# A change to a kernel

A Trainium2 kernel in raw Bass for eight cores. Each change is traced through the code before it is run; then its result is given, and at the end why.

## The inputs

From the reference program:

~~~python
kernel_name = 'mk_seq_preln_d1_jaxref_r4_5c32e5'
_drawn_inputs = setup_inputs
def setup_inputs(seed: int=0):
    np.random.seed(seed)
    _w = jnp.asarray
    def _L0_attn_setup():
        import jax, jax.numpy as jnp
        import numpy as np
        B, T, D, C = (4, 2048, 256, 64)
        key = jax.random.key(seed)
        k1, k2, k3 = jax.random.split(key, 3)
        out = jax.random.normal(k1, (B, T, D), jnp.float32)
        W_write = jax.random.normal(k2, (D, D), jnp.float32) / np.float32(np.sqrt(D))
        W_read = jax.random.normal(k3, (D, D), jnp.float32) / np.float32(np.sqrt(D))
        decay = jnp.float32(4.6)
        log_alpha = jnp.log(jnp.float32(0.03))
        return {'out': out, 'W_write': W_write, 'W_read': W_read, 'decay': decay, 'log_alpha': log_alpha}
    _L0_attn_in = _L0_attn_setup()
    def _L0_ffn_setup():
        import jax, jax.numpy as jnp
        import numpy as np
        HID = 256
        INTER = 1024
        RDIM = 128
        HEADS = 4
        NUM_EXPERTS = 4096
        NUM_KEYS = 128
        TOPK = 8
        B, T = (2, 512)
        key = jax.random.key(seed)
        ks = jax.random.split(key, 8)
        s = lambda fan_in: 1.0 / np.sqrt(fan_in)
        return {'hidden_states': jax.random.normal(ks[0], (B, T, HID), jnp.float32), 'Wq': jax.random.normal(ks[1], (HEADS * RDIM, HID), jnp.float32) * s(HID), 'keys': jax.random.normal(ks[2], (HEADS, NUM_KEYS, 2, RDIM // 2), jnp.float32) * s(RDIM // 2), 'down_embed': jax.random.normal(ks[3], (NUM_EXPERTS, HID), jnp.float32) * 0.02, 'up_embed': jax.random.normal(ks[4], (NUM_EXPERTS, HID), jnp.float32) * 0.02, 'Wg': jax.random.normal(ks[5], (INTER, HID), jnp.float32) * s(HID), 'Wu': jax.random.normal(ks[6], (INTER, HID), jnp.float32) * s(HID), 'Wd': jax.random.normal(ks[7], (HID, INTER), jnp.float32) * s(INTER)}
    _L0_ffn_in = _L0_ffn_setup()
    _d = {'L0_attn_out': _L0_attn_in['out'], 'L0_attn_W_write': _L0_attn_in['W_write'], 'L0_attn_W_read': _L0_attn_in['W_read'], 'L0_attn_decay': _L0_attn_in['decay'], 'L0_attn_log_alpha': _L0_attn_in['log_alpha'], 'L0_ffn_Wq': _L0_ffn_in['Wq'], 'L0_ffn_keys': _L0_ffn_in['keys'], 'L0_ffn_down_embed': _L0_ffn_in['down_embed'], 'L0_ffn_up_embed': _L0_ffn_in['up_embed'], 'L0_ffn_Wg': _L0_ffn_in['Wg'], 'L0_ffn_Wu': _L0_ffn_in['Wu'], 'L0_ffn_Wd': _L0_ffn_in['Wd']}
    _x0 = _d['L0_attn_out']
    _d['L0_attn_out'] = jax.random.normal(jax.random.fold_in(jax.random.key(seed), 1), (8, 512, 256), dtype=_x0.dtype)
    del _x0
    return _d
def setup_inputs(seed=0):
    import zlib
    import numpy as np
    out = dict(_drawn_inputs(seed))
    spreads = {}
    factors = {'L0_ffn_Wq': 8.0, 'L0_ffn_keys': 8.0, 'L0_ffn_down_embed': 8.0, 'L0_ffn_up_embed': 8.0}
    for name, (base, spread) in spreads.items():
        noise = np.random.default_rng([zlib.crc32(name.encode()), seed]).standard_normal(out[name].shape)
        drawn = base * np.exp(spread * noise) if base else spread * noise
        out[name] = jnp.asarray(drawn.astype(out[name].dtype))
    for name, factor in factors.items():
        out[name] = (out[name] * factor).astype(out[name].dtype)
    return out
~~~

## The kernel

This version passes the check below. Parts that the changes do not touch are left out, as marked.

~~~python
from contextlib import ExitStack
import concourse.bass as bass
from concourse import mybir
ALU = mybir.AluOpType
ACT = mybir.ActivationFunctionType
F32, F16, BF16, I32, U32 = mybir.dt.float32, mybir.dt.float16, mybir.dt.bfloat16, mybir.dt.int32, mybir.dt.uint32
AX_X = mybir.AxisListType.X
NCORES = 8
P = 128
T, D = 512, 256
NQ = T // P
KC = D // P
INTER = 1024
NIC = INTER // P
# ... lines 15 to 17 left out
NI = NE // P
# ... lines 19 to 26 left out
NDOWN = NPIECE // 2
BLOCKS = NI // NDOWN
NCHUNK = 4
CHUNK = P // NCHUNK
# ... lines 31 to 33 left out
def dense_kernel(nc, x, wwrite, wreadT, scalars, wq, keys, down, up, wg, wu, wd,
                 ident_d, diffs_d, causal_d, iota_d, rank_d, umask_d, out):
    ctx = ExitStack()
    with ctx:
        def sbuf(name, cols, dt=F32):
            return ctx.enter_context(nc.sbuf_tensor(name, [P, cols], dt))
        sems = {}
        def sem(name):
            if name not in sems:
                sems[name] = ctx.enter_context(nc.semaphore(name))
            return sems[name]
# ... lines 45 to 47 left out
            def take(self, n, dt=F32):
                words = n if dt in (F32, I32, U32) else n // 2
                v = self.whole[:, self.at:self.at + words]
                self.at += words
                assert self.at <= self.whole.shape[1], self.at
                return v if dt == F32 else v.bitcast(dt)
        embs = sbuf("embs", NPIECE * PIECE)
        raw_emb = embs[:, :]
        parts = embs[:, :].bitcast(F16).rearrange("p (m s c) -> p m s c", m=NPIECE, s=2)
        def down_w(s, k, i):
            at = k * BLOCKS * P + (i % BLOCKS) * P
            return parts[:, i // BLOCKS, s, at:at + P]
        def up_w(s, i):
            at = (i % BLOCKS) * D
            return parts[:, NDOWN + i // BLOCKS, s, at:at + D]
# ... lines 63 to 72 left out
        zone = sbuf("zone", NI * T)
        silu_z = zone[:, :].rearrange("p (i t) -> p i t", i=NI)
        s = Region(zone)
        raw_gu = s.take(2 * KC * INTER)
        raw_wd = s.take(NIC * D)
# ... lines 78 to 85 left out
        h_s = s.take(2 * NIC * T, F16).rearrange("p (s c t) -> p s c t", s=2, c=NIC)
        wd_s = s.take(2 * NIC * D, F16).rearrange("p (s c d) -> p s c d", s=2, c=NIC)
        gate = s.take(2 * T).rearrange("p (n t) -> p n t", n=2)
        h32 = s.take(3 * T).rearrange("p (n t) -> p n t", n=3)
        one_hot = sbuf("one_hot", 6144)
# ... lines 91 to 101 left out
            return a_sb[:, n, :, at:at + NI]
        late = sbuf("late", 5 * KC * INTER // 2)
        wgu_s = late[:, 0:4 * KC * INTER // 2].bitcast(F16).rearrange("p (s g k n) -> p s g k n", s=2, g=2, k=KC)
        s = Region(late)
        g32 = s.take(2 * QUARTER * P)
        xperm = s.take(NCHUNK * D).rearrange("p (c d) -> p c d", c=NCHUNK)
        P_LATE = s.at
        p_late = [s.take(NI // 2 * QUARTER * NQ).rearrange("p (i t) -> p i t", i=NI // 2) for _ in range(4)]
        NSCALED = 3
        VECTOR_SCALED = 8
        scaled_sb = sbuf("scaled", NSCALED * PIECE)
# ... lines 113 to 119 stand in the diff
        p_late += [x1[:, 2 * n:2 * n + 2].rearrange("p q d -> p (q d)").rearrange("p (i t) -> p i t", i=NI // 2) for n in range(2)]
        top = s.take(2 * NQ * HEADS * TOPK).rearrange("p (g q h k) -> p g q h k", g=2, q=NQ, h=HEADS)
        topi = s.take(2 * NQ * HEADS * TOPK, U32).rearrange("p (g q h k) -> p g q h k", g=2, q=NQ, h=HEADS)
        comb = s.take(HEADS * 64).rearrange("p (h a b) -> p h a b", h=HEADS, a=TOPK)
        best = s.take(NQ * PICKS).rearrange("p (q h k) -> p q h k", q=NQ, h=HEADS)
        besti = s.take(NQ * PICKS, U32)
        rank_of = [s.take(NQ * PICKS, U32) for _ in range(2)]
        pick = [v.bitcast(F32) for v in rank_of]
        topf = s.take(2 * NQ * HEADS * TOPK).rearrange("p (g c r) -> p g c r", g=2, r=8)
        past = s.take(NQ * PICKS)
        esub = s.take(NQ * PICKS)
        esum = s.take(NQ * HEADS)
        table = s.take(3 * NQ * PICKS).rearrange("p (n c) -> p n c", n=3)
        tab16 = s.take(4 * P, F16).rearrange("p (n t) -> p n t", n=4)
        hit_i = s.take(BUILD * NI, F16).rearrange("p (g i) -> p g i", g=BUILD)
        hit_p = s.take(2 * BUILD * NI, F16).rearrange("p (s g i) -> p s g i", s=2, g=BUILD)
        stats = s.take(NQ * 6).rearrange("p (q n) -> p q n", q=NQ)
        mv = s.take(NQ * 2).rearrange("p (q n) -> p q n", q=NQ)
        half_var, std, r0, r1, step, shift = (s.take(NQ) for _ in range(6))
        ident = s.take(P)
        iota = s.take(P, F16)
        rank = s.take(TOPK)
# ... lines 142 to 147 stand in the diff
        PAIR = (0, 4, 6, 2)
        SCORE_BANK = (4, 5, 0, 1)
        FOLD_BANK = (6, 7, 0, 1)
        WARM_UP = 11
        ACT_FROM, ACT_MASKS = 5, 2
# ... lines 153 to 158 stand in the diff
        mx, mxr, pw, rp, ws = (10 * n for n in range(5))
        SIM_OUT, GATE_IN, H_SCALE, MLP_OUT, Z_IN0, Z_IN, PROB, EXP_OUT = range(50, 58)
        DEC, LA, NEG, POS, NAB, EXPN, LNN, LOGG, ALPHA, EPSILON = range(60, 70)
        SQUARES = 72
        UNUSED = 80
        def weight_parts(m):
            return (kf_s[:, m].rearrange("p k n -> p (k n)"), wgu_s[:, m, 0].rearrange("p k n -> p (k n)"),
# ... lines 166 to 171 stand in the diff
        EXP_AFTER = 3
        DOWN_PIECE_AFTER = (0, 2, 3, 7, 9, 11, 13)
        UP_SQUARES_AFTER = (7, 7, 9)
        KEEP_AFTER = (17, 18, 21, 22, 26, 27)
        EARLY = 6
        ITEMS = [(n // 4, n % 4, range(0, NI // 2)) for n in range(EARLY)]
        ITEMS += [(0, n, range(NI // 2 + h * NI // 4, NI // 2 + (h + 1) * NI // 4)) for h in range(2) for n in range(4)]
        ITEMS += [(1, n, range(0, NI)) for n in (2, 3)] + [(1, n, range(NI // 2, NI)) for n in (0, 1)]
        THIRD, LAST_CUT, WHOLE, ALL_WHOLE = EARLY, EARLY + 4, EARLY + 8, len(ITEMS)
        ITEMS += [(c, e, range(0, NI)) for c in range(2, NCHUNK) for e in range(4)]
        BUILD_AFTER = (ALL_WHOLE - 1, ALL_WHOLE + 1, ALL_WHOLE + 3)
# ... lines 183 to 200 left out
        def g_ready(engine, c, first):
            k = {0: 3, NI // 2: THIRD + 3, 3 * NI // 4: LAST_CUT + 3}[first] if c == 0 else ALL_WHOLE + 4 * c - 5
# ... lines 203 to 208 left out
        def _(sp):
            sp.dma_start(xin[:, 0:2], x.rearrange("(q t) d -> t q d", t=P)[:, 0:2]).then_inc(sem("x_in0"), 16)
            sp.dma_start(col(DEC, 2), scalars).then_inc(sem("scal_in"), 16)
            for dst, src in ((ident, ident_d), (ww_sb, wwrite.rearrange("(k p) d -> p k d", p=P)),
                             (wr_sb, wreadT.rearrange("(k p) d -> p k d", p=P))):
                sp.dma_start(dst, src).then_inc(sem("mat_in"), 16)
# ... lines 215 to 223 left out
            for dst, src in ((iota, iota_d), (rank, rank_d), (umask, umask_d)):
                sp.dma_start(dst, src).then_inc(sem("const_in"), 16)
# ... lines 226 to 229 left out
            sp.wait_ge(sem("gu_full"), NIC)
# ... lines 231 to 238 left out
        def _(pe):
            def three(dst, stat, mov, ks=KC):
                n = 0
                for k in range(ks):
                    for s, m in HALVES:
                        last = pe.matmul(dst, stat(s, k), mov(m, k), start=(n == 0), stop=(n == 3 * ks - 1))
                        n += 1
                return last
            pe.wait_ge(sem("warm"), 1)
            for _ in range(WARM_UP):
                pe.matmul(bank(3), warm[:, 0:P], warm[:, P:], start=True, stop=True)
            def fold_attention(ec):
                pe.wait_ge(sem("mat_in"), 48)
                for k in range(KC):
                    last = pe.matmul(bank(2)[:, ec * D:(ec + 1) * D], ww_sb[:, k, ec * P:(ec + 1) * P], wr_sb[:, k, :],
                                     start=(k == 0), stop=(k == KC - 1))
                last.then_inc(sem("wc_full"), 1)
            def fold_keys(dc):
                for n in range(2):
                    for g in range(4):
                        last = pe.matmul(bank(FOLD_BANK[2 * dc + n])[:, g * NK:(g + 1) * NK],
                                         wq_sb[:, 4 * n + g, dc * P:(dc + 1) * P], keys_sb[:, 4 * n + g, :], start=True, stop=True)
                    last.then_inc(sem("kf_full"), 1)
            def transposed(dst, src, half, done):
                for q in (2 * half, 2 * half + 1):
                    for kc in range(KC):
                        at = (2 * kc + q % 2) * P
                        last = pe.transpose(dst[:, at:at + P], src[:, q, kc * P:(kc + 1) * P], ident)
                last.then_inc(sem(done), 1)
            fold_attention(0)
            pe.wait_ge(sem("xhat_first"), 1)
            transposed(bank(0), xhat, 0, "t1_full")
            pe.wait_ge(sem("xhat_second"), 1)
            transposed(bank(1), xhat, 1, "t1_full")
# ... lines 273 to 275 left out
            for s in range(NQ):
                for k in range(KC):
                    last = pe.matmul(bank(SCORE_BANK[s])[:, 0:T - P * s], xT[:, k, s * P:(s + 1) * P], xT[:, k, 1 + s * P:1 + T],
# ... lines 279 to 281 left out
            for n in range(2):
                for q in (2 * n, 2 * n + 1):
                    for k in range(KC):
                        last = pe.matmul(bank(2 + n)[:, (q % 2) * D:(q % 2 + 1) * D], xT[:, k, 1 + q * P:1 + (q + 1) * P],
                                         wc[:, k, :], start=(k == 0), stop=(k == KC - 1))
                last.then_inc(sem("v_full"), 1)
            def reads(n):
                pe.wait_ge(sem("v_out"), n + 1)
                for q in (2 * n, 2 * n + 1):
                    pe.wait_ge(sem("att"), q + 1)
                    for s in range(q + 1):
# ... lines 293 to 298 stand in the diff
                transposed(bank(2 + half), x2n, half, "t2_full")
            def similarities(q, n):
                pe.wait_ge(sem("x2_hi"), q // 2 + 1)
                for s, m in HALVES:
                    if (s, m) == (1, 0):
                        pe.wait_ge(sem("x2_lo"), KC * (q // 2 + 1))
                    for k in range(KC):
                        last = pe.matmul(bank(PAIR[q] + n), x2s[:, s, k].rearrange("p (t q) -> p q t", q=NQ)[:, q],
                                         kf_s[:, m, k, n * 512:(n + 1) * 512], start=((s, m, k) == (0, 0, 0)),
# ... lines 308 to 313 stand in the diff
            pe.wait_ge(sem("att"), NQ)
            fold_keys(1)
            reads(1)
            second_transpose(0)
            pe.wait_ge(sem("kf_lo"), 2 * KC)
            similarities(0, 0)
# ... lines 320 to 328 stand in the diff
                if c < 4:
                    pe.wait_ge(sem("sim_out"), 2 * c + 2)
                else:
                    pe.wait_ge(sem("mlp_free"), c - 3)
                for g in range(2):
                    if c == 0:
                        pe.wait_ge(sem(("gate_lo", "up_lo")[g]), 1)
                    if c == NIC // 2:
                        pe.wait_ge(sem("up_lo"), 2)
                    last = three(bank(PAIR[c % 4] + g), lambda s, k: wgu_s[:, s, g, k, c * P:(c + 1) * P],
# ... lines 339 to 350 stand in the diff
                for n in (2 * half, 2 * half + 1):
                    last = three(bank(DOWN_BANK + half)[:, (n % 2) * D:(n % 2 + 1) * D], lambda s, c: h_s[:, s, c, n * P:(n + 1) * P],
                                 lambda s, c: wd_s[:, s, c, :], ks=NIC)
                last.then_inc(sem("down_full"), 1)
            def tables():
                pe.wait_ge(sem("indices"), 1)
                pe.wait_ge(sem("probs"), 1)
                for m in range(3):
                    last = pe.transpose(bank(TABLE_BANK)[:, m * P:(m + 1) * P], table[:, m, :], ident)
                last.then_inc(sem("tab_full"), 1)
            def scatter(n):
# ... lines 362 to 373 left out
                for t in range(QUARTER):
                    g = (n % 2) * QUARTER + t
                    for part in range(2):
                        last = pe.matmul(bank(4 + 2 * (n % 2) + t // 4)[:, (t % 4) * P:(t % 4 + 1) * P],
# ... lines 378 to 380 left out
            def up_proj(c, blocks):
                if blocks[0] == 0 or (c == 0 and blocks[0] >= NI // 2):
                    g_ready(pe, c, blocks[0])
                if blocks[0] == 0 and c >= 2:
                    pe.wait_ge(sem("fin"), c - 1)
                for i in blocks:
                    if c == 0 and i % BLOCKS == 0:
                        pe.wait_ge(sem("emb_lo"), NDOWN + i // BLOCKS + 1)
                    for m, w in HALVES:
                        last = pe.matmul(bank(UP_BANK[c % 2])[:, 0:D], g_s[:, c % 2, m, i, :], up_w(w, i),
                                         start=(i == 0 and (m, w) == HALVES[0]), stop=(i == NI - 1 and (m, w) == HALVES[-1]))
                if blocks[-1] == NI - 1:
# ... lines 393 to 398 stand in the diff
                    mlp_down(DOWN_AFTER.index(i))
                for n, at in enumerate(SCATTER_AFTER):
                    if i == at:
                        scatter(n)
            pe.wait_ge(sem("z_out"), NI - 1)
            scattered = len(SCATTER_AFTER)
            for n in range(NQUARTER):
                c, e = n // 4, n % 4
                up_proj(c, range(e * NI // 4, (e + 1) * NI // 4))
                for _ in range(SCATTERS_AFTER_UP[n] if n < len(SCATTERS_AFTER_UP) else 1):
                    if scattered < NQUARTER:
# ... lines 410 to 412 left out
        def _(act):
            def copy(dst, src, scale=1.0):
                return act.activation(dst, src, ACT.Copy, scale=scale)
# ... lines 416 to 421 left out
            def normalised(norm, n, dst, src, tiles, done):
                act.wait_ge(sem(norm + "_scale"), n + 1)
                for q in tiles:
                    last = act.activation(dst[:, q], src[:, q], ACT.Identity, bias=shift[:, q:q + 1], scale=r1[:, q:q + 1])
                last.then_inc(sem(done), 1)
# ... lines 427 to 439 left out
            act.activation(decay_tab, diffs, ACT.Exp, scale=col(LOGG)).then_inc(sem("decay_exp"), 1)
            def squares(n, src, into):
                if n >= 2:
                    act.wait_ge(sem("squares"), n)
                act.activation(squared[n][0:src.shape[0]], src, ACT.Square, accum_out=into).then_inc(sem("squares"), 1)
            act.wait_ge(sem("wc_full"), 2)
            copy(wc.rearrange("p k d -> p (k d)"), bank(2), col(ALPHA)).then_inc(sem("wc"), 1)
            act.wait_ge(sem("max_zero"), 1)
            act.wait_ge(sem("wq_in"), 16)
            squares(0, wq_sb.rearrange("p g d -> p (g d)"), col(mx + WQ)[0:HALF])
# ... lines 450 to 452 left out
            for n in range(2):
                act.wait_ge(sem("v_full"), n + 1)
                copy(v_sb[:, 2 * n:2 * n + 2].rearrange("p q d -> p (q d)"), bank(2 + n)).then_inc(sem("v_out"), 1)
            def kf_hi(n):
                act.wait_ge(sem("kf_full"), n + 1)
                copy(kf_s[:, 0, n // 2, n % 2 * 512:(n % 2 + 1) * 512], bank(FOLD_BANK[n]), col(ws + KF)).then_inc(sem("kf_hi"), 1)
            def x2_hi(half):
                act.wait_ge(sem("t2_full"), half + 1)
                copy(x2s[:, 0].rearrange("p k (t q) -> p k q t", q=NQ)[:, :, 2 * half:2 * half + 2],
                     bank(2 + half).rearrange("p (k q t) -> p k q t", k=KC, q=2), X_SCALE).then_inc(sem("x2_hi"), 1)
            act.wait_ge(sem("wd_in"), 16)
            squares(1, raw_wd, col(mx + WD_))
            def table_squares(n):
                act.wait_ge(sem(f"dn_in{n}" if n < 4 else f"upw_in{n - 4}"), 16)
                squares(2 + n, raw_emb[:, n * LOOK:(n + 1) * LOOK], col(SQUARES + n) if n else col(mx + DN0))
# ... lines 468 to 477 left out
            load_table(ACT.Silu, 3)
            normalised("ln2", 1, x2n, x1, (3,), "x2n_second")
            x2_hi(1)
            act.wait_ge(sem("w_scales"), 1)
            copy(gate_hi, raw_gu[:, 0:KC * INTER], col(ws + WG)).then_inc(sem("gate_hi"), 1)
            act.wait_ge(sem("up_scaled"), 1)
            copy(up_hi, raw_up).then_inc(sem("up_hi"), 1)
            def sim_out(q):
                for n in range(2):
                    act.wait_ge(sem("sim_full"), 2 * q + n + 1)
                    copy(sim[:, q, 4 * n:4 * n + 4].rearrange("p g k -> p (g k)"), bank(PAIR[q] + n),
                         col(SIM_OUT)).then_inc(sem("sim_out"), 1)
            def silu_gate(c):
                act.wait_ge(sem("gu_full"), c + 1)
                if c >= 2:
                    act.wait_ge(sem("mlp_free"), c - 1)
                act.activation(gate[:, c % 2], bank(PAIR[c % 4]), ACT.Silu, scale=col(GATE_IN)).then_inc(sem("gate"), 1)
            def h_hi(c):
                act.wait_ge(sem("mlp_free"), c + 1)
                copy(h_s[:, 0, c], h32[:, c % 3]).then_inc(sem("h_hi"), 1)
            def emb_hi(m):
                if m < VECTOR_SCALED:
                    act.wait_ge(sem("dn_scales"), 1 if m < 2 else 2)
                    if m >= NSCALED:
                        act.wait_ge(sem("emb_lo"), m - NSCALED + 1)
                    copy(scaled[:, m % NSCALED], raw_emb[:, m * PIECE:(m + 1) * PIECE], col(ws + (DN0 if m < 2 else DN))).then_inc(sem("dn_scaled"), 1)
                    act.wait_ge(sem("dn_scaled"), m + 1)
                else:
                    act.wait_ge(sem("scaled"), m - VECTOR_SCALED + 1)
# ... lines 507 to 513 stand in the diff
                    act.wait_ge(sem("perm_in"), 16 * NCHUNK * NQ)
                copy(p_late[n], bank(4 + 2 * (n % 2), 2).rearrange("p (t i) -> p i t", i=NI)[:, NI // 2:]).then_inc(sem("p_late"), 1)
            def g_hi(k):
                act.wait_ge(sem("g32"), k + 1)
                if k == 0:
                    act.wait_ge(sem("z_full"), NI // 2)
                if k == 4:
                    act.wait_ge(sem("z_full"), 3 * NI // 4)
                if k == WHOLE:
                    act.wait_ge(sem("z_full"), NI)
                if ITEMS[k][0] >= 2:
# ... lines 525 to 533 left out
            for c in range(1, NIC):
# ... lines 535 to 540 left out
            h_hi(NIC - 1)
# ... lines 542 to 544 left out
            for i in range(NI):
# ... lines 546 to 548 left out
                if i == TABLES_AFTER:
                    act.wait_ge(sem("tab_full"), 1)
                    copy(tab16[:, 0:2], bank(TABLE_BANK)[:, 0:2 * P].rearrange("p (n t) -> p n t", n=2)).then_inc(sem("tab_ij"), 1)
                    copy(tab16[:, 2], bank(TABLE_BANK)[:, 2 * P:3 * P], P_SCALE).then_inc(sem("tab_hi"), 1)
                if i in DOWN_PIECE_AFTER:
                    emb_hi(1 + DOWN_PIECE_AFTER.index(i))
                if i == EXP_AFTER:
                    act.wait_ge(sem("esub"), 1)
                    act.activation(esub, esub, ACT.Exp).then_inc(sem("exped"), 1)
                    load_table(ACT.Silu, 4)
# ... lines 559 to 578 left out
        def _(dve):
            def chained(name, between=()):
                count = [0]
                between = list(between)
                def link(ins):
                    count[0] += 1
                    ins.then_inc(sem(name), 1)
                    if between:
                        between.pop(0)()
                    dve.wait_ge(sem(name), count[0])
                return link
            def split(dst, src, scale, hi):
                return dve.scalar_tensor_tensor(dst, src, scale, hi, ALU.mult, ALU.subtract)
            def step_past():
                dve.sem_inc(sem("dve_steps"), 1)
            def moments(src, tiles):
                for q in tiles:
                    last = dve.bn_stats(stats[:, q], src[:, q])
                return last
            def norm_scale(norm, n, tiles, link, left):
# ... lines 599 to 603 left out
                dve.wait_ge(sem(norm + "_var"), n + 1)
                link(dve.tensor_scalar(half_var[:, part], mv[:, part, 1], EPS, -0.5, ALU.add, ALU.mult))
                dve.wait_ge(sem(norm + "_std"), n + 1)
                link(dve.reciprocal(r0[:, part], std[:, part]))
                link(dve.tensor_tensor(step[:, part], r0[:, part], r0[:, part], ALU.mult))
                link(dve.tensor_tensor(step[:, part], step[:, part], half_var[:, part], ALU.mult))
                link(dve.scalar_tensor_tensor(r1[:, part], step[:, part], 1.5, r0[:, part], ALU.add, ALU.mult))
                dve.scalar_tensor_tensor(shift[:, part], mv[:, part, 0], -1.0, r1[:, part], ALU.mult, ALU.mult).then_inc(sem(norm + "_scale"), 1)
            def normalise(dst, src, tiles, done):
                for q in tiles:
                    last = dve.tensor_scalar(dst[:, q], src[:, q], mv[:, q, 0:1], r1[:, q:q + 1], ALU.subtract, ALU.mult)
# ... lines 615 to 636 stand in the diff
                dve.scalar_tensor_tensor(col(LOGG), col(POS), -1.0, col(LNN), ALU.mult, ALU.subtract).then_inc(sem("log_gamma"), 1)
            dve.memset(warm, 0.0).then_inc(sem("warm"), 1)
# ... lines 639 to 644 stand in the diff
                if q % 2 == 0:
                    dve.wait_ge(sem(f"x_in{q // 2}"), 16)
                moments(xin, (q,)).then_inc(sem("ln1_stats"), 1)
            for q in range(NQ - 1):
                dve.wait_ge(sem("ln1_stats"), q + 1)
                aggregate(q)
            dve.wait_ge(sem("ln1_stats"), NQ)
            norm_scale("ln1", 0, range(NQ), chained("ln1_chain"), (3,))
            normalise(xhat, xin, (0, 1), "xhat_first")
            dve.wait_ge(sem("scal_in"), 16)
            dve.tensor_scalar(col(NEG), col(DEC), -1.0, None, ALU.mult).then_inc(sem("scal_chain"), 1)
# ... lines 656 to 658 left out
            for n in range(2):
                dve.wait_ge(sem("t1_full"), n + 1)
                dve.tensor_copy(xT[:, :, 1 + n * T // 2:1 + (n + 1) * T // 2],
                                bank(n).rearrange("p (k t) -> p k t", k=KC)).then_inc(sem("xT"), 1)
            def masked(s):
                dve.wait_ge(sem("s_full"), s + 1)
                dve.tensor_tensor(att[s], bank(SCORE_BANK[s])[:, 0:T - P * s], decay_tab[:, 0:T - P * s], ALU.mult).then_inc(sem("att"), 1)
            log_gamma()
            dve.wait_ge(sem("key_in"), 16)
            dve.wait_ge(sem("max_zero"), 1)
            dve.tensor_reduce(col(mx + KEY)[0:HALF], keys_sb.rearrange("p g k -> p (g k)"), AX_X, ALU.max, apply_absolute_value=True).then_inc(sem("key_max"), 1)
            dve.wait_ge(sem("gate_in"), 16)
            largest(mx + WG, raw_gu[:, 0:KC * INTER], "w_max")
# ... lines 672 to 678 stand in the diff
            dve.wait_ge(sem("kf_chain"), 1)
            dve.tensor_scalar(col(pw + WQ), col(mxr + WQ), 2.0 ** 64, 2.0 ** -48, ALU.mult, ALU.max).then_inc(sem("kf_chain"), 1)
            dve.wait_ge(sem("kf_chain"), 2)
            dve.tensor_scalar(col(pw + KEY), col(mxr + KEY), 2.0 ** -48, 2.0 * HALF, ALU.max, ALU.mult).then_inc(sem("kf_chain"), 1)
            dve.wait_ge(sem("kf_chain"), 4)
            dve.tensor_tensor(col(pw + KF), col(pw + WQ), col(pw + KEY), ALU.mult).then_inc(sem("kf_chain"), 1)
            dve.wait_ge(sem("kf_chain"), 5)
            dve.reciprocal(col(rp + KF), col(pw + KF)).then_inc(sem("kf_chain"), 1)
            dve.tensor_scalar(col(SIM_OUT), col(pw + KF), 1.0 / (X_SCALE * W_SCALE), None, ALU.mult).then_inc(sem("sim_scale"), 1)
            dve.wait_ge(sem("kf_chain"), 6)
            dve.tensor_scalar(col(ws + KF), col(rp + KF), W_SCALE, None, ALU.mult).then_inc(sem("kf_scales"), 1)
            dve.wait_ge(sem("up_in"), 16)
            largest(mx + WU, raw_gu[:, KC * INTER:], "w_max")
# ... lines 692 to 695 left out
            def kf_low(n):
                at = slice(n % 2 * 512, (n % 2 + 1) * 512)
                dve.wait_ge(sem("kf_hi"), n + 1)
                split(kf_s[:, 1, n // 2, at], bank(FOLD_BANK[n]), col(ws + KF), kf_s[:, 0, n // 2, at]).then_inc(sem("kf_lo"), 1)
            def x2_low(half):
                dve.wait_ge(sem("x2_hi"), half + 1)
                for k in range(KC):
                    hi, lo = (x2s[:, m, k].rearrange("p (t q) -> p q t", q=NQ)[:, 2 * half:2 * half + 2] for m in range(2))
                    split(lo, bank(2 + half)[:, 2 * k * P:2 * (k + 1) * P].rearrange("p (q t) -> p q t", q=2), X_SCALE,
                          hi).then_inc(sem("x2_lo"), 1)
            def down_step(n):
                def run():
                    if n:
# ... lines 709 to 715 stand in the diff
                dve.tensor_tensor(x1[:, 2 * n:2 * n + 2].rearrange("p q d -> p (q d)"), bank(4 + n),
                                  xin[:, 2 * n:2 * n + 2].rearrange("p q d -> p (q d)"), ALU.add).then_inc(sem("x1"), 1)
                dve.wait_ge(sem("x1"), n + 1)
            def second_norm(n):
                link = chained(f"ln2_chain{n}")
                link(moments(x1, (2 * n, 2 * n + 1)))
                norm_scale("ln2", n, (2 * n, 2 * n + 1), link, (2 * n, 2 * n + 1))
                normalise(x2n, x1, (2 * n,), "x2n_first")
            after_attention(0)
            second_norm(0)
            for m in (0, 2, 1, 3):
                kf_low(m)
            after_attention(1)
# ... lines 729 to 736 stand in the diff
            link(dve.tensor_scalar(col(Z_IN0), col(pw + DN0), 1.0 / (X_SCALE * W_SCALE), None, ALU.mult))
            dve.sem_inc(sem("w_scales"), 1)
            dve.sem_inc(sem("dn_scales"), 1)
            x2_low(1)
            raw_up = raw_gu[:, KC * INTER:]
            dve.tensor_scalar(raw_up, raw_up, col(ws + WU), None, ALU.mult).then_inc(sem("up_scaled"), 1)
            dve.tensor_scalar(raw_wd, raw_wd, col(ws + WD_), None, ALU.mult).then_inc(sem("down_scaled"), 1)
            def top8_halves(q):
                dve.wait_ge(sem("sim_out"), 2 * q + 2)
                if q:
                    dve.wait_ge(sem("topped"), q)
# ... lines 748 to 771 left out
            def hidden(c):
# ... lines 773 to 775 left out
                dve.scalar_tensor_tensor(h32[:, c % 3], bank(PAIR[c % 4] + 1), col(H_SCALE), gate[:, c % 2],
                                         ALU.mult, ALU.mult).then_inc(sem("mlp_free"), 1)
# ... lines 778 to 804 left out
            def softmax():
                link = chained("softmax_chain")
                dve.wait_ge(sem("exped"), 1)
                e3 = esub.rearrange("p (g k) -> p g k", k=8)
                link(dve.tensor_reduce(esum, e3, AX_X, ALU.add))
                link(dve.reciprocal(esum, esum))
                dve.tensor_tensor(table[:, 2, :].rearrange("p (g k) -> p g k", k=8), e3,
                                  esum.unsqueeze(2).to_broadcast([P, NQ * HEADS, 8]), ALU.mult).then_inc(sem("probs"), 1)
            def add_mlp(half):
                dve.wait_ge(sem("down_full"), half + 1)
                dve.wait_ge(sem("perm_in"), 16 * NCHUNK * NQ)
                for n in (2 * half, 2 * half + 1):
                    last = dve.scalar_tensor_tensor(xperm[:, n], bank(DOWN_BANK + half)[:, (n % 2) * D:(n % 2 + 1) * D], col(MLP_OUT),
# ... lines 818 to 841 left out
            def product(k):
# ... lines 843 to 850 left out
                if k == 0:
                    dve.wait_ge(sem("z_out"), NI // 2)
                if k == THIRD:
                    dve.wait_ge(sem("z_out"), 3 * NI // 4)
                if k == LAST_CUT:
                    dve.wait_ge(sem("z_out"), NI)
# ... lines 857 to 862 left out
                probs = (bank(4 + 2 * (n % 2), 2).rearrange("p (t i) -> p i t", i=NI)[:, here] if from_psum else
                         p_late[n][:, blocks[0] - NI // 2:blocks[-1] + 1 - NI // 2])
                dve.scalar_tensor_tensor(g_full(k), probs, col(PROB), silu_z[:, here, t0:t0 + QUARTER * NQ],
# ... lines 866 to 873 left out
            def emb_scaled(m):
                dve.wait_ge(sem("emb_lo"), m - NSCALED + 1)
                dve.tensor_scalar(scaled[:, m % NSCALED], raw_emb[:, m * PIECE:(m + 1) * PIECE], col(ws + UP), None,
                                  ALU.mult).then_inc(sem("scaled"), 1)
            def finish(c):
# ... lines 879 to 881 left out
                dve.scalar_tensor_tensor(xperm[:, c], bank(UP_BANK[c % 2])[:, 0:D], col(EXP_OUT), xperm[:, c],
                                         ALU.mult, ALU.add).then_inc(sem("fin"), 1)
            dve.wait_ge(sem("gate_hi"), 1)
            split(gate_lo, raw_gu[:, 0:KC * INTER], col(ws + WG), gate_hi).then_inc(sem("gate_lo"), 1)
# ... lines 886 to 892 left out
            hidden(2)
            top8_pairs(2)
            hidden(3)
            hidden(4)
            top8_halves(3)
            hidden(5)
            hidden(6)
            dve.wait_ge(sem("squares"), 6)
            dve.tensor_copy(col(SQUARES), col(mx + DN0)).then_inc(sem("first_quarter"), 1)
            dve.wait_ge(sem("first_quarter"), 1)
            dve.tensor_reduce(col(mx + DN), col(SQUARES, 4), AX_X, ALU.add).then_inc(sem("squared"), 1)
# ... lines 904 to 911 stand in the diff
            ranks()
            select()
            link = chained("w2_chain")
            link(dve.tensor_tensor(col(MLP_OUT), col(pw + WG), col(pw + WU), ALU.mult))
            link(dve.scalar_tensor_tensor(col(MLP_OUT), col(MLP_OUT), 8 / W_SCALE, col(pw + WD_), ALU.mult, ALU.mult))
            softmax()
            indices()
            dve.wait_ge(sem("upw_in3"), 16)
            largest(SQUARES + 7, raw_emb[:, (NDOWN * PIECE + 3 * LOOK):], "up_largest")
            dve.wait_ge(sem("tab_hi"), 1)
            split(tab16[:, 3], bank(TABLE_BANK)[:, 2 * P:3 * P], P_SCALE, tab16[:, 2]).then_inc(sem("tab_lo"), 1)
            build(0)
            add_mlp(0)
            add_mlp(1)
            build(1)
            dve.wait_ge(sem("up_largest"), 1)
            dve.tensor_tensor(col(SQUARES + 7), col(SQUARES + 7), col(SQUARES + 7), ALU.mult).then_inc(sem("up_largest"), 1)
            dve.wait_ge(sem("up_largest"), 2)
            dve.wait_ge(sem("squares"), 9)
# ... lines 931 to 938 stand in the diff
            product(0)
            emb_scaled(NDOWN + 1)
            product(1)
            emb_scaled(NDOWN + 2)
            g_lo(0)
            product(2)
            emb_scaled(NDOWN + 3)
            product(3)
            g_lo(1)
            emb_scaled(NDOWN + 4)
            build(3)
# ... lines 950 to 968 left out
                product(k)
                if k not in (LAST_CUT, ALL_WHOLE):
                    g_lo(k - 1)
                if k == ALL_WHOLE - 1:
                    g_lo(k)
                if k in BUILD_AFTER:
                    build(ACT_FROM + BUILD_AFTER.index(k))
                if k in (ALL_WHOLE + 1, ALL_WHOLE + 5):
                    finish(ITEMS[k][0] - 2)
            g_lo(len(ITEMS) - 1)
            finish(NCHUNK - 2)
# ... lines 980 to 998 stand in the diff
            for n in range(2):
                lo, raw, hi = (v.rearrange("p (k n) -> p k n", k=KC)[:, :, n * INTER // 2:(n + 1) * INTER // 2]
                               for v in (up_lo, raw_gu[:, KC * INTER:], up_hi))
                pool.tensor_tensor(lo, raw, hi, ALU.subtract).then_inc(sem("up_lo"), 1)
            pool.wait_ge(sem("down_hi"), 1)
            pool.tensor_tensor(down_lo, raw_wd, down_hi, ALU.subtract).then_inc(sem("down_lo"), 1)
            def emb_lo(m):
                pool.wait_ge(sem("emb_hi"), m + 1)
                pool.tensor_tensor(parts[:, m, 1], scaled[:, m % NSCALED], parts[:, m, 0], ALU.subtract).then_inc(sem("emb_lo"), 1)
            def h_lo(c):
                pool.wait_ge(sem("h_hi"), c + 1)
                pool.tensor_tensor(h_s[:, 1, c], h32[:, c % 3], h_s[:, 0, c], ALU.subtract).then_inc(sem("h_lo"), 1)
            def select():
                pool.wait_ge(sem("hit"), 3)
                pool.tensor_tensor(hit_key[1], hit[1], topf[:, 1].unsqueeze(2).to_broadcast([P, NQ * HEADS, 8, 8]), ALU.mult).then_inc(sem("second_keys"), 1)
            def differ(n):
                if n == 0:
                    pool.wait_ge(sem("tab_ij"), 1)
                if n >= 2:
                    pool.wait_ge(sem("p_full"), 2 * (n - 2) + 2)
                pool.tensor_tensor(b_sb[:, n % 2], iota.unsqueeze(1).to_broadcast([P, BUILD, P]),
                                   tab16[:, 1, BUILD * n:BUILD * (n + 1)].unsqueeze(2).to_broadcast([P, BUILD, P]),
                                   ALU.subtract).then_inc(sem("b_differ"), 1)
            for c in range(NIC):
# ... lines 1023 to 1031 stand in the diff
            emb_lo(3)
# ... lines 1033 to 1040 stand in the diff
                emb_lo(m)
            differ(3)
            emb_lo(NDOWN + 2)
            emb_lo(NDOWN + 3)
            differ(4)
            for m in range(4, NDOWN):
                emb_lo(NDOWN + m)
            differ(ACT_FROM)
            for k in range(EARLY, len(ITEMS)):
                if k in POOL_LOW:
                    pool.wait_ge(sem("g_hi"), k + 1)
# ... lines 1052 to 1054 left out
def kernel(L0_attn_out, L0_attn_W_write, L0_attn_W_read, L0_attn_decay, L0_attn_log_alpha, L0_ffn_Wq,
# ... lines 1056 to 1065 left out
    down = np.asarray(L0_ffn_down_embed).reshape(NDOWN, BLOCKS * P, KC, P).transpose(3, 0, 2, 1).reshape(P, -1)
# ... lines 1067 to 1095 left out
    done = np.stack([r.results[b]["out_0"] for b in range(NCORES)]).reshape(NCORES, NCHUNK, CHUNK, NQ, D)
    return np.ascontiguousarray(done.transpose(0, 3, 1, 2, 4)).reshape(NCORES, T, D)
~~~

## The check

Each version is built for the chip and then run in the instruction-level simulator with its race detector on. The run must end, and the outputs must be finite and agree with the reference within bounds. A version can fail by a data race, a semaphore race, a deadlock, NaN or inf, wrong values, a read of memory that it has not written, or a refusal by the build. The simulator fills memory that was never written with NaN and refuses most reads of bytes that still belong to an earlier tile.

## Change 1, to the kernel above

~~~diff
--- before.py
+++ after.py
@@ -113,7 +113,7 @@
         scaled = scaled_sb[:, :].rearrange("p (n c) -> p n c", c=PIECE)
         squared = [scaled[:, n].bitcast(BF16) for n in (0, 1, 0, 2, 2, 2)]
         squared += [late[:, P_LATE + n * PIECE:P_LATE + (n + 1) * PIECE].bitcast(BF16) for n in (0, 1, 0)]
-        small = sbuf("small", 6000)
+        small = sbuf("small", 6104)
         s = Region(small)
         x2s = s.take(2 * KC * T, F16).rearrange("p (s k t) -> p s k t", s=2, k=KC)
         x1 = s.take(NQ * D).rearrange("p (q d) -> p q d", q=NQ)
@@ -142,6 +142,7 @@
         umask = s.take(NQ)
         scal = s.take(96)
         warm = s.take(P + 512, F16)
+        ones = s.take(P)
         psum = ctx.enter_context(nc.psum_tensor("psum", [P, 8 * 512], F32))
         def bank(n, count=1):
             return psum[:, 512 * n:512 * (n + count)]
@@ -153,6 +154,8 @@
         UP_BANK = (2, 3)
         DOWN_BANK = 6
         TABLE_BANK = 4
+        KEY_SUM_BANK, W_SUM_BANK, TABLE_SUM_BANK = 3, 2, 3
+        Z_BANKS = 3
         def col(n, k=1):
             return scal[:, n:n + k]
         KF, WG, WU, WD_, DN0, DN, UP, WQ, KEY = range(9)
@@ -166,6 +169,7 @@
                     wgu_s[:, m, 1].rearrange("p k n -> p (k n)"), wd_s[:, m].rearrange("p c d -> p (c d)"))
         LOOK = NDOWN * PIECE // 4
         DOWN_AFTER, TABLES_AFTER = (3, 7), 7
+        DOWN_SUM_AFTER, UP_SUM_AFTER = 1, 18
         UP_PIECE_AFTER = (17, 18, 20, 22, 23, 25, 27, 29)
         SCATTER_AFTER = (9, 11, 19, 20, 23, 24, 28, 30)
         SCATTERS_AFTER_UP = (0, 0, 0, 2)
@@ -293,6 +297,8 @@
                         last = pe.matmul(bank(4 + n)[:, (q % 2) * D:(q % 2 + 1) * D], att[s][:, (q - s) * P:(q - s + 1) * P],
                                          v_sb[:, s, :], start=(s == 0), stop=(s == q))
                 last.then_inc(sem("r_full"), 1)
+            def summed(dst, src, done):
+                pe.matmul(dst, ones, src, start=True, stop=True).then_inc(sem(done), 1)
             def second_transpose(half):
                 pe.wait_ge(sem("x2n_first"), half + 1)
                 pe.wait_ge(sem("x2n_second"), half + 1)
@@ -308,6 +314,11 @@
                                          stop=((s, m, k) == (1, 0, KC - 1)))
                 last.then_inc(sem("sim_full"), 1)
             reads(0)
+            pe.wait_ge(sem("squares"), 1)
+            pe.wait_ge(sem("key_max"), 1)
+            pe.wait_ge(sem("ones"), 1)
+            pe.wait_ge(sem("v_out"), 2)
+            summed(bank(KEY_SUM_BANK)[:, 0:2], col(mx + WQ, 2), "key_summed")
             pe.wait_ge(sem("wq_in"), 16)
             pe.wait_ge(sem("key_in"), 16)
             fold_keys(0)
@@ -320,9 +331,15 @@
             pe.wait_ge(sem("x1"), 2)
             similarities(0, 1)
             similarities(1, 0)
+            pe.wait_ge(sem("key_sums"), 1)
             second_transpose(1)
             similarities(1, 1)
+            pe.wait_ge(sem("w_max"), 2)
+            pe.wait_ge(sem("squares"), 3)
+            summed(bank(W_SUM_BANK)[:, 0:4], col(mx + WG, 4), "w_summed")
             for q in range(2, NQ):
+                if q == 3:
+                    pe.wait_ge(sem("w_scales"), 1)
                 for n in range(2):
                     similarities(q, n)
             for c in range(NIC):
@@ -339,12 +356,12 @@
                                  lambda s, k: x2s[:, s, k])
                 last.then_inc(sem("gu_full"), 1)
             def z(i):
-                if i < 4:
+                if i < Z_BANKS:
                     pe.wait_ge(sem("mlp_free"), (5, 8)[i // 2])
                 else:
-                    pe.wait_ge(sem("z_out"), i - 3)
+                    pe.wait_ge(sem("z_out"), i - Z_BANKS + 1)
                 pe.wait_ge(sem("emb_lo"), i // BLOCKS + 1)
-                three(bank(i % 4), lambda s, k: down_w(s, k, i), lambda s, k: x2s[:, s, k]).then_inc(sem("z_full"), 1)
+                three(bank(i % Z_BANKS), lambda s, k: down_w(s, k, i), lambda s, k: x2s[:, s, k]).then_inc(sem("z_full"), 1)
             def mlp_down(half):
                 pe.wait_ge(sem("h_lo"), NIC)
                 pe.wait_ge(sem("down_lo"), 1)
@@ -393,6 +410,14 @@
                     last.then_inc(sem("up"), 1)
             for i in range(NI):
                 z(i)
+                if i == DOWN_SUM_AFTER:
+                    pe.wait_ge(sem("squared"), 1)
+                    pe.wait_ge(sem("mlp_free"), NIC)
+                    summed(bank(TABLE_SUM_BANK)[:, 0:1], col(mx + DN), "e_summed")
+                if i == UP_SUM_AFTER:
+                    pe.wait_ge(sem("upw_squared"), 1)
+                    pe.wait_ge(sem("dn_scales"), 2)
+                    summed(bank(TABLE_SUM_BANK)[:, 1:2], col(mx + UP), "e_summed")
                 if i == TABLES_AFTER:
                     tables()
                 if i in DOWN_AFTER:
@@ -507,7 +532,7 @@
                 copy(parts[:, m, 0], scaled[:, m % NSCALED]).then_inc(sem("emb_hi"), 1)
             def silu_of(i):
                 act.wait_ge(sem("z_full"), i + 1)
-                act.activation(silu_z[:, i], bank(i % 4), ACT.Silu, scale=col(Z_IN0 if i < 2 * BLOCKS else Z_IN)).then_inc(sem("z_out"), 1)
+                act.activation(silu_z[:, i], bank(i % Z_BANKS), ACT.Silu, scale=col(Z_IN0 if i < 2 * BLOCKS else Z_IN)).then_inc(sem("z_out"), 1)
             def keep_late(n):
                 act.wait_ge(sem("p_used"), n + 1)
                 if n == 4:
@@ -615,22 +640,22 @@
                 last.then_inc(sem(done), 1)
             def largest(n, v, done):
                 dve.tensor_reduce(col(n), v, AX_X, ALU.max, apply_absolute_value=True).then_inc(sem(done), 1)
-            def scales(first, n, link):
-                link(dve.tensor_scalar(col(mxr + first, n), col(mxr + first, n), 1e-30, None, ALU.max))
+            def scales(first, n, link, total):
+                link(dve.tensor_scalar(col(mxr + first, n), total, 1e-30, None, ALU.max))
                 link(dve.tensor_scalar(col(pw + first, n).bitcast(I32), col(mxr + first, n).bitcast(I32), EXPONENT, None, ALU.bitwise_and))
                 link(dve.reciprocal(col(rp + first, n), col(pw + first, n)))
                 link(dve.tensor_scalar(col(ws + first, n), col(rp + first, n), W_SCALE, None, ALU.mult))
-            def root_scale_steps(first, n):
+            def root_scale_steps(first, n, total):
                 return (
-                    lambda: dve.tensor_scalar(col(mxr + first, n), col(mxr + first, n), 1e-36, None, ALU.max),
+                    lambda: dve.tensor_scalar(col(mxr + first, n), total, 1e-36, None, ALU.max),
                     lambda: dve.tensor_scalar(col(pw + first, n).bitcast(I32), col(mxr + first, n).bitcast(I32), 1, EXPONENT,
                                               ALU.arith_shift_right, ALU.bitwise_and),
                     lambda: dve.tensor_scalar(col(pw + first, n), col(pw + first, n), 2.0 ** 64, None, ALU.mult),
                     lambda: dve.reciprocal(col(rp + first, n), col(pw + first, n)),
                     lambda: dve.tensor_scalar(col(ws + first, n), col(rp + first, n), W_SCALE, None, ALU.mult),
                 )
-            def root_scales(first, n, link):
-                for run in root_scale_steps(first, n):
+            def root_scales(first, n, link, total):
+                for run in root_scale_steps(first, n, total):
                     link(run())
             def log_gamma():
                 dve.wait_ge(sem("ln_scal"), 1)
@@ -639,6 +664,7 @@
             dve.memset(xT[:, :, 0:1], 0.0).then_inc(sem("zero_col"), 1)
             dve.memset(col(EPSILON), EPS).then_inc(sem("epsilon"), 1)
             dve.memset(col(mx + WQ, 2), 0.0).then_inc(sem("max_zero"), 1)
+            dve.memset(ones, 1.0).then_inc(sem("ones"), 1)
             def aggregate(q):
                 return dve.bn_aggr(mv[:, q], stats[:, q])
             for q in range(NQ):
@@ -672,7 +698,9 @@
             dve.wait_ge(sem("decay_tab"), 1)
             for s in range(2):
                 masked(s)
-            dve.wait_ge(sem("key_maxed"), 1)
+            dve.wait_ge(sem("key_summed"), 1)
+            dve.tensor_copy(col(mxr + WQ, 2), bank(KEY_SUM_BANK)[:, 0:2]).then_inc(sem("key_sums"), 1)
+            dve.wait_ge(sem("key_sums"), 1)
             dve.tensor_scalar(col(mxr + WQ).bitcast(I32), col(mxr + WQ).bitcast(I32), 1, EXPONENT,
                               ALU.arith_shift_right, ALU.bitwise_and).then_inc(sem("kf_chain"), 1)
             dve.tensor_scalar(col(mxr + KEY).bitcast(I32), col(mxr + KEY).bitcast(I32), EXPONENT, None, ALU.bitwise_and).then_inc(sem("kf_chain"), 1)
@@ -709,7 +737,7 @@
                         dve.wait_ge(sem("wd_chain"), n)
                     down_steps[n]().then_inc(sem("wd_chain"), 1)
                 return run
-            down_steps = root_scale_steps(WD_, 2)
+            down_steps = root_scale_steps(WD_, 2, bank(W_SUM_BANK)[:, 2:4])
             dve.wait_ge(sem("xsum"), 1)
             def after_attention(n):
                 dve.wait_ge(sem("r_full"), n + 1)
@@ -729,8 +757,8 @@
             x2_low(0)
             second_norm(1)
             link = chained("w_chain", [down_step(m) for m in range(len(down_steps))])
-            dve.wait_ge(sem("w_maxed"), 1)
-            scales(WG, 2, link)
+            dve.wait_ge(sem("w_summed"), 1)
+            scales(WG, 2, link, bank(W_SUM_BANK)[:, 0:2])
             link(dve.tensor_scalar(col(GATE_IN), col(pw + WG), 1.0 / (X_SCALE * W_SCALE), None, ALU.mult))
             link(dve.tensor_scalar(col(H_SCALE), col(rp + WG), 1.0 / (8 * X_SCALE * W_SCALE), None, ALU.mult))
             dve.wait_ge(sem("wd_chain"), len(down_steps))
@@ -904,8 +932,8 @@
             hidden(7)
             top8_pairs(3)
             link = chained("dn_chain")
-            dve.wait_ge(sem("e_maxed"), 1)
-            root_scales(DN, 1, link)
+            dve.wait_ge(sem("e_summed"), 1)
+            root_scales(DN, 1, link, bank(TABLE_SUM_BANK)[:, 0:1])
             link(dve.tensor_scalar(col(Z_IN), col(pw + DN), 1.0 / (X_SCALE * W_SCALE), None, ALU.mult))
             link(dve.tensor_scalar(col(PROB), col(rp + DN), 16 / P_SCALE, None, ALU.mult))
             dve.sem_inc(sem("dn_scales"), 1)
@@ -931,8 +959,8 @@
             dve.tensor_reduce(col(mx + UP), col(SQUARES + 4, 4), AX_X, ALU.add).then_inc(sem("upw_squared"), 1)
             build(2)
             link = chained("upw_chain")
-            dve.wait_ge(sem("e_maxed"), 2)
-            root_scales(UP, 1, link)
+            dve.wait_ge(sem("e_summed"), 2)
+            root_scales(UP, 1, link, bank(TABLE_SUM_BANK)[:, 1:2])
             link(dve.tensor_scalar(col(EXP_OUT), col(pw + DN), 1.0 / 16, None, ALU.mult))
             link(dve.scalar_tensor_tensor(col(EXP_OUT), col(EXP_OUT), 1.0 / W_SCALE, col(pw + UP), ALU.mult, ALU.mult))
             emb_scaled(NDOWN)
@@ -980,19 +1008,12 @@
             finish(NCHUNK - 1)
         @block.gpsimd
         def _(pool):
-            MAX = bass.bass_isa.ReduceOp.max
             pool.wait_ge(sem("xhat_first"), 1)
             pool.wait_ge(sem("xhat_second"), 1)
             pool.tensor_tensor(xin, xin, xhat, ALU.add).then_inc(sem("xsum"), 1)
             pool.wait_ge(sem("causal_in"), 16)
             pool.wait_ge(sem("decay_exp"), 1)
             pool.tensor_tensor(decay_tab, decay_tab, causal, ALU.mult).then_inc(sem("decay_tab"), 1)
-            pool.wait_ge(sem("squares"), 1)
-            pool.wait_ge(sem("key_max"), 1)
-            pool.partition_all_reduce(col(mxr + WQ, 2), col(mx + WQ, 2), P, MAX).then_inc(sem("key_maxed"), 1)
-            pool.wait_ge(sem("w_max"), 2)
-            pool.wait_ge(sem("squares"), 3)
-            pool.partition_all_reduce(col(mxr + WG, 4), col(mx + WG, 4), P, MAX).then_inc(sem("w_maxed"), 1)
             kf_hi, gate_hi, up_hi, down_hi = weight_parts(0)
             kf_lo, gate_lo, up_lo, down_lo = weight_parts(1)
             pool.wait_ge(sem("up_hi"), 1)
@@ -1023,9 +1044,6 @@
                 h_lo(c)
                 if c == 2:
                     emb_lo(0)
-                if c == 6:
-                    pool.wait_ge(sem("squared"), 1)
-                    pool.partition_all_reduce(col(mxr + DN), col(mx + DN), P, MAX).then_inc(sem("e_maxed"), 1)
             emb_lo(1)
             select()
             emb_lo(2)
@@ -1033,8 +1051,6 @@
             differ(0)
             differ(1)
             emb_lo(4)
-            pool.wait_ge(sem("upw_squared"), 1)
-            pool.partition_all_reduce(col(mxr + UP), col(mx + UP), P, MAX).then_inc(sem("e_maxed"), 1)
             differ(2)
             emb_lo(5)
             for m in range(6, NDOWN + 2):
~~~

### Trace

**1. Hunks in order.**
- `small` grows from 6000 to 6104 words, and `ones = s.take(P)` follows `warm`.
- Constants: `KEY_SUM_BANK, W_SUM_BANK, TABLE_SUM_BANK = 3, 2, 3`, `Z_BANKS = 3`, and `DOWN_SUM_AFTER, UP_SUM_AFTER = 1, 18`.
- PE: a new `summed` helper, a ones-matmul into PSUM. It is called after `reads(0)` (bank 3), before `similarities(2, 0)` (bank 2), and after `z(1)` and `z(18)` (bank 3).
- PE waits: `key_sums` before `second_transpose(1)`, and `w_scales` before q = 3.
- `z` and `silu_of` rotate over three banks.
- DVE: `scales` and `root_scales` read `total` from PSUM; `ones` is memset; `key_sums` copies bank 3.
- Pool: four `partition_all_reduce` blocks go, with their waits on `squares`, `key_max`, `w_max`, `squared` and `upw_squared`.

**2. Space.** With HEADS 4, PICKS 32 and BUILD 16 (sizes the views suggest), `small` takes 2048 (x2s, x1), 512 (top, topi), 256 (comb), 256 (best, besti), 256 (rank_of), 256 (topf), 256 (past, esub), 16, 384, 256, 256 (hit_i), 512 (hit_p), 56, 128, 64, 8, 4, 96, 320 and 128, which is 6068 ≤ 6104. In words the total is embs 16384 + zone 16384 + one_hot 6144 + late 5120 + scaled 3072 + small 6104 = 53208, or 212832 bytes. The Trainium skill's SBUF page gives about 208 KiB usable, 212992 bytes. That leaves almost nothing, if the unseen lines hold no further allocation.

**3. Operand legality.** The stationary operand is `ones`, fp32 [128, 128]; the moving operand is 1 to 4 fp32 columns of `scal`; the output is fp32 in one bank. DVE then reads PSUM with a single tensor input. Who writes each column? `mx + WQ, 2` is memset on all partitions (`max_zero`) before the halves are filled, so partitions 64 to 127 hold 0. `mx + WG, 4` is written by two `largest` calls (`w_max` 2) and `squares(1)`, `squares(2)` (`squares` 3). `mx + DN` comes with `squared`, and `mx + UP` with `upw_squared`. `ones` is waited for. No NaN column enters.

**4. Key sum, bank 3.** Before it, v lives in bank 3, and ACT's second copy gives `v_out` 2; PE waits for exactly that. After the sum, which DVE's `tensor_copy(col(mxr + WQ, 2), bank(KEY_SUM_BANK)[:, 0:2])` reads, PE writes banks 6 and 7 (fold 0), 0 and 1 (fold 1), 5 (`reads(1)`), 2 (transpose 0), then 0, 1 and 4. The next write to bank 3 is `second_transpose(1)`, behind `key_sums` 1. Could it cycle? DVE has released `att` 1 and 2 and `key_max` before it waits for `key_summed`, and ACT's v copies need only `v_full`. No cycle.

**5. Weight sum, bank 2.** Transpose 0 was read there by `x2_hi(0)` and `x2_low(0)`. `similarities(0, 0)` has waited `x2_hi` 1 and `x2_lo` 2, so the bank is free. DVE's first `scales` step reads columns 0:2 and `down_step(0)` reads 2:4. The next writer of bank 2 is `similarities(3, 0)` through PAIR[3] = 2, after `w_scales` 1, and DVE increments that after `wait_ge(sem("wd_chain"), len(down_steps))`. Both reads are finished. For deadlock: DVE reaches `w_summed` after `second_norm(1)`, so PE's transpose 1 has its input; `similarities(1, 1)` needs only half 0. `squares` 3 must precede ACT's `w_scales` wait, in lines left out; the old reduce needed the same count before `w_scales` could come.

**6. Three z banks.** z(0), z(1): `mlp_free` 5, banks 0 and 1, last held by c = 4. z(2): `mlp_free` 8, bank 2, last held by c = 7. z(3): `z_out` 1, bank 0. z(18): `z_out` 16, bank 0, last used by z(15). z(31): `z_out` 29, bank 1, last used by z(28). ACT reads the same `i % Z_BANKS`. Afterwards `up_proj(0, …)` takes bank 2, whose last z is i = 29; `z_out` 31 covers its read.

**7. Table sums, bank 3.** After z(1), PE waits `mlp_free` 8, so `hidden(7)` has read bank 3. The second sum writes column 1 after `dn_scales` 2, which follows the linked read of column 0. `start=True` clears bits, not data, and no other group is open there. `up_proj(1, …)` uses bank 3 only after products, which DVE issues after the upw chain.

**8. Does PE stopping at i = 1 starve anything?** `squared` needs `hidden(6)` and `squares` 6. From PE, `hidden(7)` needs nothing after `gu_full` 8, given before z(0). ACT's `emb_hi(2)` at i = 2 waits `dn_scales` 2; that needs `e_summed` 1, given after z(1) and independent of silu 2. It closes.

**9. Does PE stopping at i = 18 starve anything?** DVE needs `e_summed` 2 before `emb_scaled(NDOWN)`, and ACT's first up piece comes at i = 17. At worst ACT stops there with `z_out` 17; z(18) needs 16 and piece 4, converted at ACT i = 7. `upw_squared` follows add_mlp (down at i = 3 and 7), builds 0 and 1, and squares at ACT i = 7, 7, 9. All come earlier. PE then issues the sum, and DVE feeds ACT.

**10. The lookahead lost with the fourth bank.** Scatter 2 after z(19) needs `z_out` 17. Scatters 4 and 5 after z(23), z(24) need 21 and 22, while ACT's `keep_late(3)` comes at i = 22 and `keep_late(4)` at i = 26. `g_hi(4)` waits `z_full` 24; its product takes scatter 4, itself behind z(23). Nothing needs the fourth bank. The `p_used` increments are in lines left out.

**11. Pool's lost waits.** Did they order other pool accesses? `up_lo` has `up_hi`, `down_lo` has `down_hi`. `emb_lo(m)` overwrites raw pieces behind `emb_hi`, which goes back through `dn_scales` or `scaled` to the squares. `differ(2)` has `p_full` 2. Nothing depended on them.

**12. Semaphores.** `e_summed` has one incrementing engine, with the second increment behind `dn_scales` 2. `key_sums`, `w_summed` and `ones` are incremented once each. No ambiguous count.

**13. Values.** A sum replaces a maximum, so the powers of two grow. WG and WU: about 0.22 per partition, sum near 28, pw 16 where it was 0.25. `H_SCALE` then puts h near h/2048, about 2.4e-4 typically; the fp16 pair keeps an absolute step of 2^-24, an error near 6e-5 in h, and a few 1e-5 after down. KF grows from about 2^13 to 2^21. The low half loses bits, though roughly 20 remain if W_SCALE is near 2^14; W_SCALE is left out. `SIM_OUT`, `MLP_OUT` and `EXP_OUT` use the same pw, so the scaling cancels exactly. A larger pw cannot overflow fp16, and every partition gets the same sum.

**14. Weighing.** No fault was found. The riskiest new access is the weight sum in bank 2, closed by `if q == 3: pe.wait_ge(sem("w_scales"), 1)`; the table sum in bank 3 is closed by `mlp_free` at NIC. What remains is lost precision (W_SCALE unseen), and behind it the tight SBUF space. The forecast is a pass.

Verdict before the run: it passes the check (chance of passing: 80 in 100).

### Result

The version passed the check.

## Why change 1 passed

A near version deadlocked:

~~~text
DeadlockException: Deadlock detected!
simulate(): machine quiescent with 26 timeline(s) still parked — deadlock:
  core 0 I-1693: parked on SemWait { wait: SyncWait { sync_type: semaphore, id: 212, ant_name: Some("scaled"), wait_mode: sem_ge_imm, wait_value: Some(1), wait_reg: None }, receive_overhead_ns: 8 }
  core 0 I-2260: parked on SemWait { wait: SyncWait { sync_type: semaphore, id: 160, ant_name: Some("e_summed"), wait_mode: sem_ge_imm, wait_value: Some(2), wait_reg: None }, receive_overhead_ns: 7 }
[cut]
~~~

From that version to this one:

~~~diff
--- before.py
+++ after.py
@@ -170,5 +170,5 @@
         LOOK = NDOWN * PIECE // 4
         DOWN_AFTER, TABLES_AFTER = (3, 7), 7
-        DOWN_SUM_AFTER, UP_SUM_AFTER = 1, 22
+        DOWN_SUM_AFTER, UP_SUM_AFTER = 1, 18
         UP_PIECE_AFTER = (17, 18, 20, 22, 23, 25, 27, 29)
         SCATTER_AFTER = (9, 11, 19, 20, 23, 24, 28, 30)
~~~

The place most easily broken is where PE issues the second table sum. `DOWN_SUM_AFTER, UP_SUM_AFTER = 1, 18` keeps it right.

On ACT, `emb_hi` for the first up piece follows i = 17 and waits `scaled` 1. DVE raises that count in `emb_scaled(NDOWN)`, after the upw chain, which starts with `dve.wait_ge(sem("e_summed"), 2)`. PE must therefore issue the sum on what ACT has already released. With three banks z(i) waits `z_out` i − 2, so z(18) needs 16, and ACT stopped there has given 17 or 18 (the loop body's order is left out). PE reaches the sum.

In the near version the sum came after z(22), which needs `z_out` 20. With 18 at most, PE stops no later than z(21), which needs 19. It probably stops sooner, at scatter 2 after z(19): that scatter rewrites banks 4 and 5, which `product(0)` has to read first, and DVE issues `product(0)` after the same `e_summed` wait (the scatter's own waits are left out). Either way ACT waits for DVE, DVE for PE, and PE for a step behind the stop of ACT or DVE. The message prints two of these waits, `scaled` 1 and `e_summed` 2. PE's own wait is in the cut part.

The rule comes from the code: each queue runs in order, so a producer must not stand behind its own consumer.

On a chip. No chip run of this version is shown, and a pass in the simulator leaves that open.

The trace in hindsight. Step 9 decided it: "z(18) needs 16" against `z_out` 17 is the margin that the near version lacks. It did not ask how late the sum could go. With 18 as the most ACT gives, `z_out` alone would let PE reach z(20), but scatter 2 after z(19) probably stops it before that block. Step 10 names only `z_out` 17 for scatter 2 and leaves out that `product(0)`, behind the `e_summed` wait, has to read its banks first.

Step 13 is false in "KF grows from about 2^13 to 2^21". With an exponent mask in `EXPONENT`, `pw` for WQ was 2^5 (sum 512, field 136, halved 68, times 2^64), and for KEY 4 · 128 = 2^9, so 2^14. Now it is 2^21 or 2^22, since the WQ sum lies at the 32768 boundary. The scaling still cancels.

Step 2's sizes and step 5's `squares` 3 order rested on left-out lines. The pass settles the doubts over space and precision for this check.

To carry over. When a cross-engine reduction moves onto an in-order queue that also runs a bank-rotated loop, compute the loop count its consumer has released at its stop, and check that the queue reaches the reduction within it and past every other wait on the way.
